# A change to a kernel

A Trainium2 kernel in raw Bass. Each change is traced through the code before it is run; then its result is given, and at the end why.

## The inputs

From the reference program:

~~~python
kernel_name = 'mk_gnn_preln_d2_gnn_r8_896af3'
_drawn_inputs = setup_inputs
def setup_inputs(seed: int=0):
    np.random.seed(seed)
    _w = jnp.asarray
    def _rec_inputs():
        import jax
        import jax.numpy as jnp
        _gk = jax.random.key(seed)
        x = -8.776e-05 + 1 * jax.random.normal(jax.random.fold_in(_gk, 1), (1250, 512), jnp.float32)
        _s = jax.random.randint(jax.random.fold_in(_gk, 2), (20000,), 0, 1250, jnp.int32)
        _d = jax.random.randint(jax.random.fold_in(_gk, 3), (20000,), 0, 1250, jnp.int32)
        _loop = jnp.arange(1250, dtype=jnp.int32)
        src = jnp.concatenate([_s, _d, _loop])
        dst = jnp.concatenate([_d, _s, _loop])
        _o = jnp.argsort(dst, stable=True)
        src = src[_o]
        dst = dst[_o]
        edge_weight = jax.random.uniform(jax.random.fold_in(_gk, 13), (41250,), jnp.float32, 0.0, 0.999998)
        return (x, src, dst, edge_weight)
    x, src, dst, edge_weight = _rec_inputs()
    def _L0_gnn_setup():
        import jax, jax.numpy as jnp
        import numpy as np
        N_NODES = 1250
        N_EDGES = 20000
        D_FEAT = 512
        OUT_CH = 512
        key = jax.random.key(seed)
        k1, k2, k3, k4 = jax.random.split(key, 4)
        x = jax.random.normal(k1, (N_NODES, D_FEAT), dtype=jnp.float32)
        edge_index = jax.random.randint(k2, (N_EDGES, 2), 0, N_NODES, dtype=jnp.int64)
        W = jax.random.normal(k3, (OUT_CH, 2 * D_FEAT), dtype=jnp.float32) / np.sqrt(2 * D_FEAT)
        b = jax.random.normal(k4, (OUT_CH,), dtype=jnp.float32) * 0.01
        return {'x': x, 'edge_index': edge_index, 'num_local_nodes': N_NODES, 'W': W, 'b': b}
    _L0_gnn_all = _L0_gnn_setup()
    _L0_gnn_in = {k: v for k, v in _L0_gnn_all.items() if k in ('W', 'b')}
    del _L0_gnn_all
    def _L1_gnn_setup():
        import jax, jax.numpy as jnp
        import numpy as np
        N_NODES = 12500
        N_EDGES = 50000
        IN_FT = 512
        OUT_FT = 512
        key = jax.random.key(seed)
        k_feat, k_ei, k_ew, k_w, k_a = jax.random.split(key, 5)
        feat = jax.random.normal(k_feat, (N_NODES, IN_FT), dtype=jnp.float32)
        edge_index = jax.random.randint(k_ei, (2, N_EDGES), 0, N_NODES, dtype=jnp.int64)
        edge_weight = jax.random.uniform(k_ew, (N_EDGES,), dtype=jnp.float32)
        bound = float(np.sqrt(6.0 / (IN_FT + OUT_FT)))
        W = jax.random.uniform(k_w, (OUT_FT, IN_FT), dtype=jnp.float32, minval=-bound, maxval=bound)
        alpha = jnp.array(0.25, dtype=jnp.float32)
        return {'feat': feat, 'edge_index': edge_index, 'edge_weight': edge_weight, 'num_nodes': N_NODES, 'W': W, 'alpha': alpha}
    _L1_gnn_all = _L1_gnn_setup()
    _L1_gnn_in = {k: v for k, v in _L1_gnn_all.items() if k in ('W', 'alpha')}
    del _L1_gnn_all
    return {'x': x, 'src': src, 'dst': dst, 'edge_weight': edge_weight, 'L0_gnn_W': _L0_gnn_in['W'], 'L0_gnn_b': _L0_gnn_in['b'], 'L1_gnn_W': _L1_gnn_in['W'], 'L1_gnn_alpha': _L1_gnn_in['alpha']}
def setup_inputs(seed=0):
    import zlib
    import numpy as np
    out = dict(_drawn_inputs(seed))
    spreads = {}
    factors = {'L0_gnn_b': 3.811}
    for name, (base, spread) in spreads.items():
        noise = np.random.default_rng([zlib.crc32(name.encode()), seed]).standard_normal(out[name].shape)
        drawn = base * np.exp(spread * noise) if base else spread * noise
        out[name] = jnp.asarray(drawn.astype(out[name].dtype))
    for name, factor in factors.items():
        out[name] = (out[name] * factor).astype(out[name].dtype)
    return out
~~~

## The kernel

This version passes the check below. Parts that the changes do not touch are left out, as marked.

~~~python
from contextlib import ExitStack
import concourse.bass as bass
from concourse import mybir
ALU = mybir.AluOpType
ACT = mybir.ActivationFunctionType
AX = mybir.AxisListType
F32 = mybir.dt.float32
F32R = mybir.dt.float32r
BF16 = mybir.dt.bfloat16
F16 = mybir.dt.float16
I32 = mybir.dt.int32
P = 128
N = 1250
D = 512
E = 41250
BN = 125
NBLK = N // BN
NBKT = NBLK * NBLK
EROWS = 125
ECOLS = E // EROWS
TILE = 128
GRP = 4
PAIR = 2
MAXT = (E + (TILE - 1) * NBKT) // TILE + NBLK * (PAIR - 1)
NGRP = -(-MAXT // GRP)
NT = NGRP * GRP
FIELDS = 2
COUNT_COLS = 15
NCOUNT = ECOLS // COUNT_COLS
ACT_COUNT = 8
DVE_COUNT = NCOUNT - ACT_COUNT
CCOL = 15
DMA_COLS = 10
PE_COLS = CCOL - DMA_COLS
COLS_BETWEEN = (range(0, 2), range(2, 4), range(4, 6), range(6, 8), range(8, 10))
COLS_BETWEEN_LAST = (range(0, 1), range(1, 2), range(2, 3), range(3, 4), range(4, 10))
PIECES = 5
RING = 5
NEXT = 3
NCHUNK = ECOLS // CCOL
UNROLL = 4
KC = D // P
OHW = BN + 1
MAGIC = 12582912.0
EPS = 1e-5
IN_RANGE = "the offsets come from counts of started blocks and buckets, 1 to 10 or 100 by construction"
assert EROWS * ECOLS == E and NCOUNT * COUNT_COLS == ECOLS and NCHUNK * CCOL == ECOLS and NCHUNK == 2 * (NBLK + 1) and (NGRP - 4) % UNROLL == 0
def build(nc, x, src, dst, edge_weight, w0, b0, w1, alpha, out):
    table_dram = nc.dram_tensor("edge_table", [P * NT, FIELDS], F32).ap()
    with ExitStack() as top:
        def sb(name, shape, dt, scope=top, side="left"):
            return scope.enter_context(nc.sbuf_tensor(name, shape, dt, side=side))
        def sem(name):
            return top.enter_context(nc.semaphore(name))
        S = sb("S", [P, NBLK, D], F32)
        ident = sb("ident", [P, P], F32)
        iota = sb("iota", [P, NT], F32)
        local_s = sb("local_s", [P, NT], F32)
        local_d = sb("local_d", [P, NT], F32)
        weight_h = sb("weight_h", [P, NT], F32R)
        weight_l = sb("weight_l", [P, NT], F32)
        expand_at = sb("expand_at", [1, NGRP, 2 * GRP], I32)
        gather_at = sb("gather_at", [1, NGRP, 2 * GRP], I32)
        ident_b = sb("ident_b", [P, P], BF16)
        alpha_t = sb("alpha_t", [P, 1], F32)
        minus_no = sb("minus_no", [P, 1], F32)
        eps_t = sb("eps_t", [P, 1], F32)
        neg_mean = sb("neg_mean", [P, NBLK], F32)
        rstd = sb("rstd", [P, NBLK], F32)
        shift = sb("shift", [P, NBLK], F32)
        scope_ab = ExitStack()
        a_hi = sb("a_hi", [BN, NBLK * D], F32R, scope_ab, "right")
        a_lo = sb("a_lo", [BN, NBLK * D], F32R, scope_ab, "right")
        b_hi = sb("b_hi", [BN, NBLK * D], F32R, scope_ab, "right")
        b_lo = sb("b_lo", [BN, NBLK * D], F32R, scope_ab, "right")
        with ExitStack() as scope:
            def sb1(name, shape, dt):
                return sb(name, shape, dt, scope)
# ... lines 79 to 118 left out
            bkt_small = sb1("bkt_small", [NBKT, 8], F32)
            w_in = sb1("w_in", [P, KC, 2 * D], F32)
            w0T = sb1("w0T", [P, 2 * KC, D], F32)
            apart = [w0T.rearrange("p c d -> p (c d)")[0:EROWS, k * 3 * D:k * 3 * D + COUNT_COLS * NBKT]
                     .rearrange("p (c b) -> p c b", c=COUNT_COLS) for k in range(2)]
            bias_row = sb1("bias_row", [1, D], F32)
            n_bkt, t1, t2, t3, src_start, col_base, dst_coef, all_one = (bkt_small[:, i:i + 1] for i in range(8))
            h1 = sb1("h1", [BN, D], F32)
            h1T = sb1("h1T", [P, KC, BN], F32)
            gate = sb1("gate", [P, 2], F32)
            sums = sb1("sums", [BN, 3, NBLK], F32)
            psum = scope.enter_context(nc.psum_tensor("psum1", [P, 8, 512], F32))
# ... lines 131 to 185 left out
            with nc.Block() as block:
                @block.sync
                def _(sp):
                    sp.dma_start(src_i[:], src.rearrange("(p c) -> p c", p=EROWS)).then_inc(edges_in, 16)
                    sp.dma_start(dst_i[:], dst.rearrange("(p c) -> p c", p=EROWS)).then_inc(edges_in, 16)
                    sp.dma_start(weight[:], edge_weight.rearrange("(p c) -> p c", p=EROWS)).then_inc(weight_in, 16)
                    sp.dma_start(S[0:BN], x.rearrange("(b p) d -> p b d", p=BN)).then_inc(x_in, 16)
                    sp.dma_start(w_in[:], w0.rearrange("(o p) i -> p o i", p=P)).then_inc(w_loaded, 16)
                    sp.dma_start(bias_row[:], b0.rearrange("(a d) -> a d", a=1)).then_inc(small_in, 16)
                    sp.dma_start(alpha_t[:], alpha.rearrange("(a d) -> a d", a=1).to_broadcast([P, 1])).then_inc(small_in, 16)
                    sp.wait_ge(cleared, 1)
                    sp.dma_start(table_dram.rearrange("(p t) f -> p (t f)", p=P),
                                 raw.rearrange("p t f -> p (t f)")).then_inc(cleared_dram, 16)
                    for k in range(2):
                        sp.wait_ge(scattered[k], 16 * DMA_COLS * (NCHUNK // 2))
                    sp.dma_start(raw.rearrange("p t f -> p (t f)"),
                                 table_dram.rearrange("(p t) f -> p (t f)", p=P)).then_inc(table_in, 16)
                    sp.wait_ge(table_in, 16)
                    sp.wait_ge(small_in, 32)
                @block.gpsimd
                def _(pool):
# ... lines 207 to 229 left out
                    def own(ins):
                        steps[0] += 1
                        ins.then_inc(pool_own, 1)
                        pool.wait_ge(pool_own, steps[0])
                    own(pool.tensor_scalar(blk_b[:], blk_a[:], -float(BN), 1.0, ALU.mult, ALU.add))
                    own(pool.tensor_tensor(blk_b[:], blk_b[:], node_f[:], ALU.add))
                    own(pool.tensor_copy(pieces[:, :, 0], blk_b[:, 0, :]))
                    own(pool.tensor_scalar(pieces[:, :, 1], blk_b[:, 1, :], float(TILE), None, ALU.mult))
                    own(pool.tensor_tensor(payload[:, :, 0], pieces[:, :, 0], pieces[:, :, 1], ALU.add))
                    pool.wait_ge(weight_in, 16)
# ... lines 240 to 246 left out
                    pool.memset(all_one, 1.0).then_inc(payload_done, 1)
                    own(pool.tensor_scalar(t1, n_bkt, -(NBLK - 1) / 2, 1.0 / NBLK, ALU.add, ALU.mult))
                    own(pool.tensor_scalar(t2, t1, MAGIC, None, ALU.add))
                    own(pool.tensor_scalar(t3, t2, -MAGIC, -float(NBLK), ALU.add, ALU.mult))
                    own(pool.tensor_tensor(t1, n_bkt, t3, ALU.add))
                    own(pool.tensor_scalar(t2, t1, -1.0, 1.0, ALU.mult, ALU.add))
                    own(pool.tensor_scalar(src_start, t2, 0.0, None, ALU.max))
                    pool.tensor_scalar(dst_coef, src_start, -float(NBLK), 1.0, ALU.mult, ALU.add).then_inc(table_coef, 1)
                    pool.wait_ge(cleared_dram, 16)
                    with pool.Fori(0, NCHUNK // 2) as it:
                        for k in range(2):
# ... lines 258 to 260 left out
                            for c in range(DMA_COLS):
                                pool.indirect_dma_start(
                                    table_dram[:, :], bass.IndirectOffsetOnAxis(ap=stage_row[k][:, c:c + 1], axis=0),
                                    stage_pay[k][:, c, :], None).then_inc(scattered[k], 16)
                    pool.wait_ge(weights_ready, 1)
                    own(pool.tensor_copy(weight_h[:], weight_all))
                    pool.tensor_tensor(weight_l[:], weight_all, weight_h[:].bitcast(F32), ALU.subtract)
                @block.vector
                def _(dve):
                    steps = [0]
                    def own(ins):
                        steps[0] += 1
                        ins.then_inc(vstep, 1)
                        dve.wait_ge(vstep, steps[0])
# ... lines 275 to 278 left out
                    own(dve.tensor_copy(node_f[:, 1, :], dst_i[:]))
                    own(dve.tensor_scalar(blk_a[:], node_f[:], -(BN - 1) / 2, 1.0 / BN, ALU.add, ALU.mult))
                    own(dve.tensor_scalar(blk_b[:], blk_a[:], MAGIC, None, ALU.add))
                    own(dve.tensor_scalar(blk_a[:], blk_b[:], -MAGIC, None, ALU.add))
                    dve.scalar_tensor_tensor(out=bucket[:], in0=blk_a[:, 0, :], scalar=float(NBLK),
                                             in1=blk_a[:, 1, :], op0=ALU.mult, op1=ALU.add).then_inc(bucket_ready, 1)
                    dve.wait_ge(bucket_ready, 1)
                    dve.wait_ge(consts, 1)
# ... lines 287 to 296 left out
                    dve.wait_ge(totals, 1)
                    own(dve.tensor_scalar(zt[:], total_ps, (TILE - 1) / 2, 1.0 / TILE, ALU.add, ALU.mult))
                    own(dve.tensor_scalar(tiles_to[:], zt[:], MAGIC, None, ALU.add))
                    own(dve.tensor_scalar(tiles_of[:], tiles_to[:], -MAGIC, None, ALU.add))
                    in_blk, pair_a, pair_b, pair_to, start = (blk_small[:, k, :] for k in range(5))
                    own(dve.tensor_reduce(in_blk, tiles_of.rearrange("p (s d) -> p s d", s=NBLK), AX.X, ALU.add))
                    own(dve.tensor_scalar(pair_a, in_blk, (PAIR - 1) / 2, 1.0 / PAIR, ALU.add, ALU.mult))
                    own(dve.tensor_scalar(pair_b, pair_a, MAGIC, None, ALU.add))
                    own(dve.tensor_scalar(pair_a, pair_b, -MAGIC, None, ALU.add))
                    own(dve.tensor_tensor_scan(pair_to, ones_row[:, 0:NBLK], pair_a, 0.0, ALU.mult, ALU.add))
                    own(dve.tensor_tensor(pair_b, pair_to, pair_a, ALU.subtract))
                    own(dve.tensor_tensor_scan(tiles_to[:], ones_row[:], tiles_of[:], 0.0, ALU.mult, ALU.add))
                    own(dve.tensor_tensor(zt[:], tiles_to[:], tiles_of[:], ALU.subtract))
                    first_of_blk = zt.rearrange("p (s d) -> p s d", s=NBLK)[:, :, 0]
                    own(dve.scalar_tensor_tensor(out=start, in0=pair_b, scalar=float(PAIR), in1=first_of_blk,
                                                 op0=ALU.mult, op1=ALU.subtract))
                    own(dve.tensor_tensor(tile_base.rearrange("p (s d) -> p s d", s=NBLK),
                                          zt.rearrange("p (s d) -> p s d", s=NBLK),
                                          start.unsqueeze(2).to_broadcast([EROWS, NBLK, NBLK]), ALU.add))
                    dve.scalar_tensor_tensor(out=slot_next[0][:], in0=tile_base[:], scalar=float(TILE), in1=above_ps,
                                             op0=ALU.mult, op1=ALU.add).then_inc(slot_step, 1)
                    def hot_column(m, k, i, first):
                        r = (k * PE_COLS + i) % RING
                        if not first:
                            dve.wait_ge(placed, m * PE_COLS + (i + 1 - RING))
                        c = DMA_COLS + i
                        dve.tensor_scalar(hot_tile[r][:], iota_h[:], tile_no[k][:, c:c + 1], None, ALU.is_equal)
                        dve.tensor_scalar(hot_lane[r][:], iota_h[:, 0:TILE], lane[k][:, c:c + 1], None,
                                          ALU.is_equal).then_inc(col_hot, 1)
                    def slots_of_chunk(it, k, first=False, behind=True):
# ... lines 327 to 347 left out
                        if not (first and k == 0):
                            dve.wait_ge(staged, m * 2)
                        dve.tensor_scalar(whole, slot[k][:], -(TILE - 1) / 2, 1.0 / TILE, ALU.add, ALU.mult).then_inc(slot_math, 1)
                        dve.wait_ge(slot_math, m * 4 + 1)
                        dve.tensor_scalar(shifted, whole, MAGIC, None, ALU.add).then_inc(slot_math, 1)
                        dve.wait_ge(slot_math, m * 4 + 2)
                        dve.tensor_scalar(tile_no[k][:], shifted, -MAGIC, None, ALU.add).then_inc(slot_math, 1)
                        dve.wait_ge(slot_math, m * 4 + 3)
                        dve.scalar_tensor_tensor(out=lane[k][:], in0=tile_no[k][:], scalar=-float(TILE), in1=slot[k][:],
                                                 op0=ALU.mult, op1=ALU.add).then_inc(slot_math, 1)
                        if first and k == 0:
                            dve.wait_ge(payload_done, 1)
# ... lines 360 to 363 left out
                        dve.scalar_tensor_tensor(out=stage_row[k][:], in0=lane[k][:, 0:DMA_COLS], scalar=float(NT),
                                                 in1=tile_no[k][:, 0:DMA_COLS], op0=ALU.mult, op1=ALU.add).then_inc(staged, 1)
                        cols = pieces[:, k * CCOL + DMA_COLS:(k + 1) * CCOL, :] if first else \
                            pieces[:, bass.ds(m * CCOL + DMA_COLS, PE_COLS), :]
# ... lines 368 to 371 left out
                    dve.wait_ge(base_out, 1)
                    dve.tensor_scalar(started[:], iota[0:NBKT, :], col_base, None, ALU.is_ge).then_inc(started_ready, 1)
                    dve.wait_ge(std_ready, 1)
                    dve.reciprocal(rstd[0:BN, :], sums[:, 2, :]).then_inc(rstd_ready, 1)
                    dve.wait_ge(rstd_ready, 1)
                    dve.tensor_tensor(shift[0:BN, :], neg_mean[0:BN, :], rstd[0:BN, :], ALU.mult).then_inc(rstd_ready, 1)
                    slots_of_chunk(0, 1, first=True)
                    with dve.Fori(1, NCHUNK // 2) as it:
# ... lines 380 to 394 left out
                def _(pe):
# ... lines 396 to 421 left out
                    pe.wait_ge(table_coef, 1)
                    pe.wait_ge(tr_out, 2 * KC)
                    pe.matmul(psum[0:1, 1, 0:NT], dst_coef, started[:], start=True, stop=True)
                    pe.matmul(psum[0:1, 4, 0:NT // PAIR], src_start, started[:, 0:NT:PAIR], start=True, stop=True)
                    pe.matmul(psum[0:1, 5, 0:NT], all_one, started[:], start=True, stop=True).then_inc(tables_ps, 1)
                    pe.wait_ge(small_in, 32)
                    def place(it, cols, first=False):
                        for i in cols:
                            pe.wait_ge(pieces_ready, it * (2 * PE_COLS) + i + 1)
                            for q in range(PIECES):
                                mm = pe.matmul(code_ps if q < 2 else weight_ps, lane_piece[i % RING][:, q, :],
                                               hot_tile[i % RING][:], start=(first and i == 0 and q in (0, 2)),
                                               stop=True, skip_group_check=True)
                            mm.then_inc(placed, 1)
                    def product(b, m):
                        pe.wait_ge(ab_out, b * 2 + 1)
                        ps = psum[0:BN, 6 + m, :]
                        if m == 0:
                            pe.matmul(ps, ones[0:1, 0:BN], bias_row[:], start=True, stop=False)
                        for c in range(KC):
                            mm = pe.matmul(ps, h1T[:, c, :], w0T[:, m * KC + c, :],
                                           start=(m == 1 and c == 0), stop=(c == KC - 1))
                        mm.then_inc(ab_ps, 1)
                    def step(it, cols=COLS_BETWEEN):
                        b = it - 1
                        pe.wait_ge(tr_out, b + 2 * KC)
                        pe.wait_ge(h_ready, b + 1)
                        for c in range(KC):
                            mm = pe.transpose(psum[:, 4, c * BN:(c + 1) * BN], h1[:, c * P:(c + 1) * P], ident[0:BN, 0:BN])
                        mm.then_inc(tr_ready, 1)
                        place(it, cols[0])
                        pe.wait_ge(tr_out, b + 2 * KC + 1)
                        product(b, 0)
                        place(it, cols[1])
# ... lines 456 to 470 left out
                def _(act):
# ... lines 472 to 474 left out
                    for c in range(ACT_COUNT):
# ... lines 476 to 480 left out
                        act.activation(onehot_act[c % 2], apart[c % 2], ACT.Relu, bias=1.0,
                                       scale=-1.0).then_inc(hot_act_ready, 1)
                    act.wait_ge(x_in, 16)
                    steps = 1
# ... lines 485 to 498 left out
                    act.activation(sums[:, 2, :], sums[:, 1, :], ACT.Sqrt, bias=eps_t[0:BN, :],
                                   scale=1.0 / D).then_inc(std_ready, 1)
                    for i in range(2 * KC):
                        act.wait_ge(tr_ready, i + 1)
                        act.copy(w0T[:, i, :], psum[:, 4 + i % 2, :]).then_inc(tr_out, 1)
                    def pieces_of(it, cols):
                        for i in cols:
                            act.wait_ge(col_hot, it * (2 * PE_COLS) + i + 1)
                            for q in range(PIECES):
                                ins = act.activation(lane_piece[i % RING][:, q, :], hot_lane[i % RING][:], ACT.Copy,
                                                     scale=stage_piece[i // PE_COLS][:, i % PE_COLS, q:q + 1])
                            ins.then_inc(pieces_ready, 1)
                    def out_of_psum(b, m, part, done):
                        cols = bass.ds(b * D, D)
                        act.copy((a_hi, b_hi, a_lo, b_lo)[2 * part + m][:, cols], psum[0:BN, 6 + m, :]).then_inc(done, 1)
                    def step(it, cols=COLS_BETWEEN):
                        b = it - 1
                        act.wait_ge(tr_ready, b + 2 * KC)
                        act.activation(h1[:], S.rearrange("p b d -> p (b d)")[0:BN, bass.ds(b * D, D)], ACT.Relu,
                                       bias=shift[0:BN, bass.ds(b, 1)], scale=rstd[0:BN, bass.ds(b, 1)]).then_inc(h_ready, 1)
                        pieces_of(it, cols[0])
                        act.wait_ge(tr_ready, b + 2 * KC + 1)
                        act.copy(h1T[:], psum[:, 4, 0:KC * BN].rearrange("p (c n) -> p c n", c=KC)).then_inc(tr_out, 1)
                        pieces_of(it, cols[1])
                        act.wait_ge(ab_ps, b * 2 + 1)
# ... lines 524 to 534 left out
                    act.activation(expand_at[:, :, 0:GRP], psum[0:1, 1, 0:NT].rearrange("p (g j) -> p g j", j=GRP),
                                   ACT.Copy, bias=float((NBLK - 1) * D), scale=float(D))
                    act.activation(gather_at[:, :, 0:GRP], psum[0:1, 5, 0:NT].rearrange("p (g j) -> p g j", j=GRP),
                                   ACT.Copy, bias=-float(BN), scale=float(BN))
                    for at in (expand_at, gather_at):
                        ins = act.activation(at[:, :, GRP:GRP + 2],
                                             psum[0:1, 4, 0:NT // PAIR].rearrange("p (g h) -> p g h", h=2),
                                             ACT.Copy, bias=-float(D), scale=float(D))
                    ins.then_inc(tables_out, 1)
                    act.wait_ge(rstd_ready, 2)
                    with act.Fori(1, NBLK) as it:
                        step(it)
                    step(NBLK, COLS_BETWEEN_LAST)
        scope_m, scope = ExitStack(), ExitStack()
        M = sb("M", [BN, NBKT, BN], F32, scope_m)
# ... lines 550 to 560 left out
        edge_ps = [psum_scope.enter_context(nc.psum_tensor(f"edge_ps{k}", [P, D], F32)) for k in range(GRP)]
        spread_ps = psum_scope.enter_context(nc.psum_tensor("spread_ps", [BN, GRP * P], F32))
        node_ps = [psum_scope.enter_context(nc.psum_tensor(f"node_ps{k}", [BN, D], F32)) for k in range(2)]
        m_ps = psum_scope.enter_context(nc.psum_tensor("m_ps", [BN, GRP, P], F32))
# ... lines 565 to 579 left out
        with nc.Block() as block:
            @block.gpsimd
            def _(pool):
                def group(g, k, first=False):
                    pool.wait_ge(hots_d, g + 1)
                    if not first:
                        pool.wait_ge(m_ready, g)
                    for f, part in enumerate((weight_h[:].bitcast(F32), weight_l)):
                        pool.tensor_tensor(hot_w[:, f], hot_d[k][:],
                                           part[:, bass.ds(g * GRP, GRP)].unsqueeze(2).to_broadcast([P, GRP, OHW]),
                                           ALU.mult).then_inc(hots_w, 1)
                group(0, 0, first=True)
                pool.memset(M[:], 0.0).then_inc(m_clear, 1)
                group(1, 1)
                with pool.Fori(1, NGRP // 2) as it:
                    group(it * 2, 0)
                    group(it * 2 + 1, 1)
            @block.tensor
            def _(pe):
                def spread(row, g):
                    pe.matmul(spread_ps[:], ident_b[0:NGRP, bass.ds(g, 1)].to_broadcast([NGRP, BN]), row[:],
                              start=True, stop=True).then_inc(spread_ready, 1)
                def sum_tile(g, j, k):
                    pe.wait_ge(lo_ready, g * GRP + j + 1)
                    sums = node_ps[j // PAIR]
                    pe.matmul(sums[:], hot_s[k][:, j, 0:BN], msg_hi[j][:], start=(j % PAIR == 0), stop=False)
                    pe.matmul(sums[:], hot_s[k][:, j, 0:BN], msg_lo[j][:], start=False,
                              stop=(j % PAIR == PAIR - 1)).then_inc(tile_summed, 1)
                def weights(g, k, first=False):
                    pe.wait_ge(hots_w, g * 2 + 2)
                    if not first:
                        pe.wait_ge(m_added, g * GRP)
                    for j in range(GRP):
                        for f in range(2):
                            mm = pe.matmul(m_ps[:, j, 0:OHW], hot_s[k][:, j, 0:BN], hot_w[:, f, j, :],
                                           start=(f == 0), stop=(f == 1))
                    mm.then_inc(m_ready, 1)
                def offsets(g):
                    _, at = nc.values_load_multi_w_load_instructions(
                        expand_at[0:1, bass.ds(g, 1), 0:GRP + 2].rearrange("p g j -> p (g j)"),
                        engines=[mybir.EngineType.PE], min_val=0, max_val=(NBLK - 1) * D,
                        skip_runtime_bounds_check_because=IN_RANGE)
                    return at
                def group(g, k, at, first=False, second=False, last=False, load_next=False):
                    at_next = None
                    for j in range(GRP):
                        a_rows = bass.ds(at[GRP + j // PAIR], D)
# ... lines 627 to 650 left out
                    return at_next
                for f, local in enumerate((local_d, local_s)):
                    for j in range(GRP):
                        mm = pe.transpose(edge_ps[f][0:NGRP, j * P:(j + 1) * P], local[:, j:NT:GRP], ident[:])
# ... lines 655 to 672 left out
            def _(act):
                def square_of(n):
                    act.wait_ge(spread_ready, n)
                    act.activation(square[:], spread_ps[:], ACT.Square, bias=minus_no[0:BN, :]).then_inc(squared, 1)
                def one_hot_of(n, hot):
                    act.wait_ge(squared, n)
                    act.activation(hot[:], square[:], ACT.Relu, bias=1.0, scale=-1.0).then_inc(turned, 1)
                def group(g, k, last=False):
                    for j in range(GRP):
                        act.wait_ge(edge_ready, g * GRP + j + 1)
                        act.activation(msg_hi[j][:], edge_ps[j][:], ACT.Relu).then_inc(hi_ready, 1)
                        if not last:
                            if j == 0:
                                act.wait_ge(turned, g * 2 + 2)
                                square_of(g * 2 + 3)
                            if j == 1:
                                one_hot_of(g * 2 + 3, turned_d[1 - k])
                                act.wait_ge(turned, g * 2 + 3)
                                square_of(g * 2 + 4)
                            if j == 2:
                                one_hot_of(g * 2 + 4, turned_s[1 - k])
                for f, row in enumerate((row_d, row_s)):
                    act.wait_ge(rows_ps, f + 1)
                    act.copy(row[:], edge_ps[f][0:NGRP, :]).then_inc(rows_out, 1)
                square_of(1)
                one_hot_of(1, turned_d[0])
                act.wait_ge(turned, 1)
                square_of(2)
                one_hot_of(2, turned_s[0])
                group(0, 0)
                group(1, 1)
                with act.Fori(0, (NGRP - 4) // UNROLL) as it:
                    for i in range(UNROLL):
                        group(it * UNROLL + 2 + i, i % 2)
                group(NGRP - 2, 0)
                group(NGRP - 1, 1, last=True)
            @block.vector
            def _(dve):
                def offsets(g, first, count):
                    _, at = nc.values_load_multi_w_load_instructions(
                        gather_at[0:1, bass.ds(g, 1), first:first + count].rearrange("p g j -> p (g j)"),
                        engines=[mybir.EngineType.DVE], min_val=0, max_val=(NBKT - 1) * BN,
                        skip_runtime_bounds_check_because=IN_RANGE)
                    return at
                def add_sums(g, h, at, first=False):
                    dve.wait_ge(tile_summed, g * GRP + (h + 1) * PAIR)
                    if not first:
                        dve.wait_ge(node_added, g * 2 + h)
                    row = nc.s_assert_within(at, 0, (NBLK - 1) * D, skip_runtime_bounds_check_because=IN_RANGE)
                    rows = S.rearrange("p b d -> p (b d)")[0:BN, bass.ds(row, D)]
                    dve.tensor_tensor(rows, rows, node_ps[h][:], ALU.add).then_inc(node_added, 1)
                def add_weights(g, j, at, first=False):
                    dve.wait_ge(m_ready, g + 1)
                    if first and j == 0:
                        dve.wait_ge(m_clear, 1)
                    else:
                        dve.wait_ge(m_added, g * GRP + j)
                    part = M.rearrange("p b n -> p (b n)")[:, bass.ds(at[j], BN)]
                    dve.tensor_tensor(part, part, m_ps[:, j, 0:BN], ALU.add).then_inc(m_added, 1)
                def make_hots(hot, local, g):
                    return dve.tensor_tensor(hot[:], iota[:, 1:1 + OHW].unsqueeze(1).to_broadcast([P, GRP, OHW]),
                                             local[:, bass.ds(g * GRP, GRP)].unsqueeze(2).to_broadcast([P, GRP, OHW]),
                                             ALU.is_equal)
                def group(g, k, first=False, second=False, last=False):
                    for j in range(GRP):
# ... lines 738 to 740 left out
                        dve.scalar_tensor_tensor(out=msg_lo[j][:], in0=edge_ps[j][:], scalar=0.0,
                                                 in1=msg_hi[j][:].bitcast(F32), op0=ALU.max,
                                                 op1=ALU.subtract).then_inc(lo_ready, 1)
                        if j == 0 and not last:
# ... lines 745 to 749 left out
                        if j == 2:
                            if not first:
                                add_weights(g - 1, 0, before, first=second)
                            if not last:
                                make_hots(hot_s[1 - k], local_s, g + 1)
                            if not first:
                                add_weights(g - 1, 1, before)
                        if j == 3:
                            if not first:
                                add_weights(g - 1, 2, before)
                            add_sums(g, 0, offsets(g, GRP, 1)[0], first=first)
                            if not first:
                                add_weights(g - 1, 3, before)
                make_hots(hot_d[0], local_d, 0).then_inc(hots_d, 1)
                make_hots(hot_s[0], local_s, 0)
                group(0, 0, first=True)
                group(1, 1, second=True)
                with dve.Fori(0, (NGRP - 4) // UNROLL) as it:
                    for i in range(UNROLL):
                        group(it * UNROLL + 2 + i, i % 2)
                group(NGRP - 2, 0)
                group(NGRP - 1, 1, last=True)
                before = offsets(NGRP - 1, 0, GRP + 2)
                add_sums(NGRP - 1, 1, before[GRP + 1])
                for j in range(GRP):
                    add_weights(NGRP - 1, j, before)
        psum_scope.close()
        scope.close()
        scope_ab.close()
        with ExitStack() as tail:
            def sb3(name, shape, dt):
                return sb(name, shape, dt, tail, "right")
            G = [sb3(f"G_{part}", [BN, NBLK, D], F32R) for part in ("hi", "lo")]
            w1_in = sb3("w1_in", [P, KC, D], F32)
            w1T = [sb3(f"w1T_{part}", [P, KC, D], F32R) for part in ("hi", "lo")]
            h2 = [sb3(f"h2_{k}", [BN, D], F32) for k in range(2)]
            h2T = [[sb3(f"h2T_{part}{k}", [P, KC, BN + 1], F32R) for part in ("hi", "lo")] for k in range(2)]
            M_d = [[sb3(f"M_{part}{k}", [BN, NBLK, BN + 1], F32R) for part in ("hi", "lo")] for k in range(2)]
            result = [sb3(f"result{k}", [BN, D], F32) for k in range(2)]
            neg_part = sb3("neg_part", [BN, D], F32)
            stats = sb3("stats", [BN, NBLK, nc.vector.BN_STATS_DIM], F32)
            mv = sb3("mv", [BN, NBLK, nc.vector.BN_AGGR_DIM], F32)
            std = sb3("std", [BN, NBLK], F32)
            psum = tail.enter_context(nc.psum_tensor("psum3", [P, 8, 512], F32))
            w1_loaded = sem("w1_loaded")
            stats_own = sem("stats_own")
            var_ready = sem("var_ready")
            std3 = sem("std3")
            rstd3 = sem("rstd3")
            h2_ready = sem("h2_ready")
            w1_ps = sem("w1_ps")
            w1_hi = sem("w1_hi")
            w1_lo = sem("w1_lo")
            h2_ps = sem("h2_ps")
            h2_hi = sem("h2_hi")
            h2_lo = sem("h2_lo")
            g_ps = sem("g_ps")
            g_hi = sem("g_hi")
            g_lo = sem("g_lo")
            m_hi = sem("m_hi")
            m_lo = sem("m_lo")
            out_ps = sem("out_ps")
            out_step = sem("out_step")
            out_ready = sem("out_ready")
            stored = [sem("stored0"), sem("stored1")]
            BATCHES = ((0, 2), (2, NBLK))
            W1_BANKS = (0, 1, 6, 7)
            def blocks_of_m(d):
                return M[:].rearrange("p (s d) n -> p s d n", d=NBLK)[:, :, d, :]
            with nc.Block() as block:
                @block.sync
                def _(sp):
                    sp.dma_start(w1_in[:], w1.rearrange("(o p) i -> p o i", p=P)).then_inc(w1_loaded, 16)
                    for b in range(NBLK):
                        sp.wait_ge(out_ready, b + 1)
                        sp.dma_start(out[b * BN:(b + 1) * BN, :], result[b % 2][:]).then_inc(stored[b % 2], 16)
                    for k in range(2):
                        sp.wait_ge(stored[k], 16 * (NBLK // 2))
                @block.vector
                def _(dve):
                    def rest(b):
                        lo, hi = BATCHES[b]
                        dve.wait_ge(std3, b + 1)
                        dve.reciprocal(rstd[0:BN, lo:hi], std[:, lo:hi]).then_inc(rstd3, 1)
                        dve.wait_ge(rstd3, 2 * b + 1)
                        dve.scalar_tensor_tensor(out=shift[0:BN, lo:hi], in0=mv[:, lo:hi, 0], scalar=-1.0,
                                                 in1=rstd[0:BN, lo:hi], op0=ALU.mult, op1=ALU.mult).then_inc(rstd3, 1)
                    def low_of(out, value, high, done):
                        dve.tensor_tensor(out, value, high.bitcast(F32), ALU.subtract).then_inc(done, 1)
                    def low_of_h2(b):
                        dve.wait_ge(h2_hi, b + 1)
                        low_of(h2T[b % 2][1][:, :, 0:BN], psum[:, 2 + b % 2, 0:KC * BN].rearrange("p (c n) -> p c n", c=KC),
                               h2T[b % 2][0][:, :, 0:BN], h2_lo)
                    def low_of_w1(i):
                        dve.wait_ge(w1_hi, i + 1)
                        low_of(w1T[1][:, i, :], psum[:, W1_BANKS[i], :], w1T[0][:, i, :], w1_lo)
                    for b, (lo, hi) in enumerate(BATCHES):
                        for n in range(lo, hi):
                            dve.bn_stats(stats[:, n, :], S[0:BN, n, :]).then_inc(stats_own, 1)
                            if n == 3:
                                rest(0)
                        for n in range(lo, hi):
                            dve.wait_ge(stats_own, n + 1)
                            dve.bn_aggr(mv[:, n, :], stats[:, n, :]).then_inc(var_ready, 1)
                    for b in range(2):
                        low_of_h2(b)
                    for i in range(KC):
                        low_of_w1(i)
                    rest(1)
                    def low_of_m(d):
                        dve.wait_ge(m_hi, d + 1)
                        if d >= 2:
                            dve.wait_ge(out_ps, d - 1)
                        low_of(M_d[d % 2][1][:, :, 0:BN], blocks_of_m(d), M_d[d % 2][0][:, :, 0:BN], m_lo)
                    for b in range(NBLK):
                        if b >= 2:
                            dve.wait_ge(g_ps, b - 1)
                            low_of_h2(b)
                        if b >= 1:
                            dve.wait_ge(g_hi, b)
                            low_of(G[1][:, b - 1, :], psum[0:BN, 4 + (b - 1) % 2, :], G[0][:, b - 1, :], g_lo)
                    low_of_m(0)
                    dve.wait_ge(g_hi, NBLK)
                    low_of(G[1][:, NBLK - 1, :], psum[0:BN, 4 + (NBLK - 1) % 2, :], G[0][:, NBLK - 1, :], g_lo)
                    low_of_m(1)
                    for b in range(NBLK):
                        o = psum[0:BN, (6 + b) % 8, :]
                        res = result[b % 2]
                        dve.wait_ge(out_ps, b + 1)
                        if b + 2 < NBLK:
                            low_of_m(b + 2)
                        if b >= 2:
                            dve.wait_ge(stored[b % 2], 16 * (b // 2))
                        if b >= 1:
                            dve.wait_ge(out_ready, b)
                        dve.tensor_scalar(neg_part[:], o, 0.0, alpha_t[0:BN, :], ALU.min, ALU.mult).then_inc(out_step, 1)
                        dve.wait_ge(out_step, 2 * b + 1)
                        dve.scalar_tensor_tensor(out=res[:], in0=o, scalar=0.0, in1=neg_part[:], op0=ALU.max,
                                                 op1=ALU.add).then_inc(out_step, 1)
                        dve.wait_ge(out_step, 2 * b + 2)
                        dve.tensor_tensor(res[:], res[:], S[0:BN, b, :], ALU.add).then_inc(out_ready, 1)
                @block.scalar
                def _(act):
                    def deviation(b):
                        lo, hi = BATCHES[b]
                        act.wait_ge(var_ready, hi)
                        act.activation(std[:, lo:hi], mv[:, lo:hi, 1], ACT.Sqrt, bias=eps_t[0:BN, :]).then_inc(std3, 1)
                    def normal(b):
                        act.activation(h2[b % 2][:], S[0:BN, b, :], ACT.Relu, bias=shift[0:BN, b:b + 1],
                                       scale=rstd[0:BN, b:b + 1]).then_inc(h2_ready, 1)
                    def high_of_m(d):
                        act.copy(M_d[d % 2][0][:, :, 0:BN], blocks_of_m(d)).then_inc(m_hi, 1)
                    def high_of_h2(b):
                        act.wait_ge(h2_ps, b + 1)
                        act.copy(h2T[b % 2][0][:, :, 0:BN],
                                 psum[:, 2 + b % 2, 0:KC * BN].rearrange("p (c n) -> p c n", c=KC)).then_inc(h2_hi, 1)
                    deviation(0)
                    act.wait_ge(rstd3, 2)
                    normal(0)
                    normal(1)
                    high_of_h2(0)
                    high_of_h2(1)
                    for i in range(KC):
                        act.wait_ge(w1_ps, i + 1)
                        act.copy(w1T[0][:, i, :], psum[:, W1_BANKS[i], :]).then_inc(w1_hi, 1)
                    deviation(1)
                    act.wait_ge(rstd3, 4)
                    for b in range(NBLK):
                        if b >= 2:
                            act.wait_ge(g_ps, b - 1)
                            high_of_h2(b)
                        if b + 2 < NBLK:
                            normal(b + 2)
                        if b >= 1:
                            act.wait_ge(g_ps, b)
                            act.copy(G[0][:, b - 1, :], psum[0:BN, 4 + (b - 1) % 2, :]).then_inc(g_hi, 1)
                    high_of_m(0)
                    act.wait_ge(g_ps, NBLK)
                    act.copy(G[0][:, NBLK - 1, :], psum[0:BN, 4 + (NBLK - 1) % 2, :]).then_inc(g_hi, 1)
                    high_of_m(1)
                    for d in range(2, NBLK):
                        act.wait_ge(out_ps, d - 1)
                        high_of_m(d)
                @block.tensor
                def _(pe):
                    def product(ps, stationary, moving, first, last):
                        pe.matmul(ps, stationary[0], moving[0], start=first, stop=False)
                        pe.matmul(ps, stationary[1], moving[0], start=False, stop=False)
                        return pe.matmul(ps, stationary[0], moving[1], start=False, stop=last)
                    def turn(b):
                        pe.wait_ge(h2_ready, b + 1)
                        if b >= 2:
                            pe.wait_ge(h2_lo, b - 1)
                        for c in range(KC):
                            mm = pe.transpose(psum[:, 2 + b % 2, c * BN:(c + 1) * BN], h2[b % 2][:, c * P:(c + 1) * P],
                                              ident[0:BN, 0:BN])
                        mm.then_inc(h2_ps, 1)
                    turn(0)
                    turn(1)
                    pe.wait_ge(w1_loaded, 16)
                    for i in range(KC):
                        for o in range(KC):
                            mm = pe.transpose(psum[:, W1_BANKS[i], o * P:(o + 1) * P], w1_in[:, o, i * P:(i + 1) * P], ident[:])
                        mm.then_inc(w1_ps, 1)
                    pe.wait_ge(w1_lo, KC)
                    for b in range(NBLK):
                        if b >= 1 and b + 1 < NBLK:
                            turn(b + 1)
                        pe.wait_ge(h2_lo, b + 1)
                        if b >= 2:
                            pe.wait_ge(g_lo, b - 1)
                        for c in range(KC):
                            mm = product(psum[0:BN, 4 + b % 2, :], [part[:, c, 0:BN] for part in h2T[b % 2]],
                                         [part[:, c, :] for part in w1T], c == 0, c == KC - 1)
                        mm.then_inc(g_ps, 1)
                    for d in range(NBLK):
                        pe.wait_ge(m_lo, d + 1)
                        if d >= 8:
                            pe.wait_ge(out_step, 2 * (d - 8) + 2)
                        for s in range(NBLK):
                            if d == 0:
                                pe.wait_ge(g_lo, s + 1)
                            mm = product(psum[0:BN, (6 + d) % 8, :], [part[:, s, 0:BN] for part in M_d[d % 2]],
                                         [part[:, s, :] for part in G], s == 0, s == NBLK - 1)
                        mm.then_inc(out_ps, 1)
        scope_m.close()
_INS = ['x', 'src', 'dst', 'edge_weight', 'L0_gnn_W', 'L0_gnn_b', 'L1_gnn_W', 'L1_gnn_alpha']
def kernel(**inputs):
    import numpy as _np
    import concourse.bacc as _bacc
    from concourse import mybir as _mybir
    from concourse.bass_utils import run_bass_kernel_spmd as _run
    nc = _bacc.Bacc("TRN2", target_bir_lowering=False, num_devices=1)
    arrays, args = {}, []
    for name in _INS:
        a = _np.ascontiguousarray(inputs[name])
        arrays[f"in_{name}_dram"] = a
        args.append(nc.dram_tensor(f"in_{name}_dram", a.shape, _mybir.dt.from_np(a.dtype), kind="ExternalInput").ap())
    out = nc.dram_tensor("out_dram", (N, D), F32, kind="ExternalOutput").ap()
    build(nc, *args, out)
    r = _run(nc, [arrays], core_ids=[0])
    return r.results[0]["out_dram"]
~~~

## The check

Each version is built for the chip and then run in the instruction-level simulator with its race detector on. The run must end, and the outputs must be finite and agree with the reference within bounds. A version can fail by a data race, a semaphore race, a deadlock, NaN or inf, wrong values, a read of memory that it has not written, or a refusal by the build. The simulator fills memory that was never written with NaN and refuses most reads of bytes that still belong to an earlier tile.

## Change 1, to the kernel above

~~~diff
--- before.py
+++ after.py
@@ -33,7 +33,7 @@
 DMA_COLS = 10
 PE_COLS = CCOL - DMA_COLS
 COLS_BETWEEN = (range(0, 2), range(2, 4), range(4, 6), range(6, 8), range(8, 10))
-COLS_BETWEEN_LAST = (range(0, 1), range(1, 2), range(2, 3), range(3, 4), range(4, 10))
+COLS_BETWEEN_LAST = (range(0, 1), range(1, 3), range(3, 5), range(5, 7), range(7, 10))
 PIECES = 5
 RING = 5
 NEXT = 3
@@ -786,7 +786,8 @@
             h2T = [[sb3(f"h2T_{part}{k}", [P, KC, BN + 1], F32R) for part in ("hi", "lo")] for k in range(2)]
             M_d = [[sb3(f"M_{part}{k}", [BN, NBLK, BN + 1], F32R) for part in ("hi", "lo")] for k in range(2)]
             result = [sb3(f"result{k}", [BN, D], F32) for k in range(2)]
-            neg_part = sb3("neg_part", [BN, D], F32)
+            below = [sb3(f"below{k}", [BN, D], F32) for k in range(2)]
+            minus_alpha = sb3("minus_alpha", [BN, 1], F32)
             stats = sb3("stats", [BN, NBLK, nc.vector.BN_STATS_DIM], F32)
             mv = sb3("mv", [BN, NBLK, nc.vector.BN_AGGR_DIM], F32)
             std = sb3("std", [BN, NBLK], F32)
@@ -809,7 +810,9 @@
             m_hi = sem("m_hi")
             m_lo = sem("m_lo")
             out_ps = sem("out_ps")
-            out_step = sem("out_step")
+            out_above = sem("out_above")
+            out_below = sem("out_below")
+            alpha_ready = sem("alpha_ready")
             out_ready = sem("out_ready")
             stored = [sem("stored0"), sem("stored1")]
             BATCHES = ((0, 2), (2, NBLK))
@@ -843,19 +846,29 @@
                     def low_of_w1(i):
                         dve.wait_ge(w1_hi, i + 1)
                         low_of(w1T[1][:, i, :], psum[:, W1_BANKS[i], :], w1T[0][:, i, :], w1_lo)
-                    for b, (lo, hi) in enumerate(BATCHES):
-                        for n in range(lo, hi):
+                    dve.tensor_scalar(minus_alpha[:], alpha_t[0:BN, :], -1.0, None, ALU.mult).then_inc(alpha_ready, 1)
+                    dve.wait_ge(alpha_ready, 1)
+                    def sums_of(blocks):
+                        for n in blocks:
                             dve.bn_stats(stats[:, n, :], S[0:BN, n, :]).then_inc(stats_own, 1)
-                            if n == 3:
-                                rest(0)
-                        for n in range(lo, hi):
+                    def moments_of(blocks):
+                        for n in blocks:
                             dve.wait_ge(stats_own, n + 1)
                             dve.bn_aggr(mv[:, n, :], stats[:, n, :]).then_inc(var_ready, 1)
-                    for b in range(2):
-                        low_of_h2(b)
-                    for i in range(KC):
-                        low_of_w1(i)
+                    sums_of(range(0, 2))
+                    moments_of(range(0, 2))
+                    sums_of(range(2, 4))
+                    rest(0)
+                    sums_of(range(4, 8))
+                    low_of_h2(0)
+                    low_of_h2(1)
+                    sums_of(range(8, NBLK))
+                    moments_of(range(2, NBLK))
+                    low_of_w1(0)
+                    low_of_w1(1)
                     rest(1)
+                    low_of_w1(2)
+                    low_of_w1(3)
                     def low_of_m(d):
                         dve.wait_ge(m_hi, d + 1)
                         if d >= 2:
@@ -880,14 +893,13 @@
                             low_of_m(b + 2)
                         if b >= 2:
                             dve.wait_ge(stored[b % 2], 16 * (b // 2))
-                        if b >= 1:
-                            dve.wait_ge(out_ready, b)
-                        dve.tensor_scalar(neg_part[:], o, 0.0, alpha_t[0:BN, :], ALU.min, ALU.mult).then_inc(out_step, 1)
-                        dve.wait_ge(out_step, 2 * b + 1)
-                        dve.scalar_tensor_tensor(out=res[:], in0=o, scalar=0.0, in1=neg_part[:], op0=ALU.max,
-                                                 op1=ALU.add).then_inc(out_step, 1)
-                        dve.wait_ge(out_step, 2 * b + 2)
-                        dve.tensor_tensor(res[:], res[:], S[0:BN, b, :], ALU.add).then_inc(out_ready, 1)
+                            dve.wait_ge(out_ready, b - 1)
+                        dve.scalar_tensor_tensor(out=res[:], in0=o, scalar=0.0, in1=S[0:BN, b, :], op0=ALU.max,
+                                                 op1=ALU.add).then_inc(out_above, 1)
+                        dve.wait_ge(out_above, b + 1)
+                        dve.wait_ge(out_below, b + 1)
+                        dve.scalar_tensor_tensor(out=res[:], in0=below[b % 2][:], scalar=minus_alpha[:], in1=res[:],
+                                                 op0=ALU.mult, op1=ALU.add).then_inc(out_ready, 1)
                 @block.scalar
                 def _(act):
                     def deviation(b):
@@ -910,9 +922,10 @@
                     high_of_h2(0)
                     high_of_h2(1)
                     for i in range(KC):
+                        if i == 2:
+                            deviation(1)
                         act.wait_ge(w1_ps, i + 1)
                         act.copy(w1T[0][:, i, :], psum[:, W1_BANKS[i], :]).then_inc(w1_hi, 1)
-                    deviation(1)
                     act.wait_ge(rstd3, 4)
                     for b in range(NBLK):
                         if b >= 2:
@@ -927,9 +940,14 @@
                     act.wait_ge(g_ps, NBLK)
                     act.copy(G[0][:, NBLK - 1, :], psum[0:BN, 4 + (NBLK - 1) % 2, :]).then_inc(g_hi, 1)
                     high_of_m(1)
-                    for d in range(2, NBLK):
-                        act.wait_ge(out_ps, d - 1)
-                        high_of_m(d)
+                    for d in range(NBLK):
+                        act.wait_ge(out_ps, d + 1)
+                        if d + 2 < NBLK:
+                            high_of_m(d + 2)
+                        if d >= 2:
+                            act.wait_ge(out_ready, d - 1)
+                        act.activation(below[d % 2][:], psum[0:BN, (6 + d) % 8, :], ACT.Relu,
+                                       scale=-1.0).then_inc(out_below, 1)
                 @block.tensor
                 def _(pe):
                     def product(ps, stationary, moving, first, last):
@@ -965,7 +983,8 @@
                     for d in range(NBLK):
                         pe.wait_ge(m_lo, d + 1)
                         if d >= 8:
-                            pe.wait_ge(out_step, 2 * (d - 8) + 2)
+                            pe.wait_ge(out_above, d - 7)
+                            pe.wait_ge(out_below, d - 7)
                         for s in range(NBLK):
                             if d == 0:
                                 pe.wait_ge(g_lo, s + 1)
~~~

### Trace

1. The hunks, in order.
- `COLS_BETWEEN_LAST` is regrouped from sizes 1,1,1,1,6 to 1,2,2,2,3. It feeds `place` and `pieces_of` in `step(NBLK, ...)` and touches `pieces_ready`, `placed`, `col_hot`.
- `neg_part` gives way to `below[0..1]` [125, 512] and `minus_alpha` [125, 1].
- `out_step` gives way to `out_above`, `out_below`, `alpha_ready`.
- DVE writes `minus_alpha`. The statistics, `rest`, `low_of_h2` and `low_of_w1` are reordered (`stats_own`, `var_ready`, `std3`, `rstd3`, banks 0, 1, 2, 3, 6, 7).
- The DVE output loop becomes two `scalar_tensor_tensor`, reading PSUM bank (6+b)%8 and `below[b % 2]`.
- ACT moves `deviation(1)` into the w1 loop at i == 2.
- The ACT tail loop gains a Relu of bank (6+d)%8 into `below[d % 2]`.
- PE waits on `out_above` and `out_below` for d ≥ 8.

2. `COLS_BETWEEN_LAST`. The ranges 0, 1-2, 3-4, 5-6, 7-9 cover 0 to 9 once and in order, so the final counts of `pieces_ready` and `placed` are unchanged. With `it` = 10, `place` of column i needs `pieces_ready` ≥ 101+i. ACT issues `pieces_of(it, cols[1])` (columns 1, 2) before `act.wait_ge(ab_ps, b * 2 + 1)`. Column 2 needs `col_hot` ≥ 103. `hot_column` for it needs `placed` ≥ m·5 + 2 + 1 − 5 with m = 20, so 98, which the previous step supplies. PE runs `product(b, 0)` before `place(it, cols[1])`, so this printed part has no cycle. The rest of `step` and `slots_of_chunk` is left out and is not judged.

3. `minus_alpha`. `alpha_t` is loaded in the first block, closed by `sp.wait_ge(small_in, 32)`. DVE writes `minus_alpha` and passes `dve.wait_ge(alpha_ready, 1)` before any read. Both pointer and streams of the last instruction start at partition 0.

4. Can the reordered prologue form a cycle?
- DVE: stats 0, 1 and moments give `var_ready` = 2. ACT `deviation(0)` gives `std3` = 1, and `rest(0)` brings `rstd3` to 2.
- ACT `normal(0)`, `normal(1)` feed PE `turn(0)`, `turn(1)`, and ACT then brings `h2_hi` to 2. DVE `low_of_h2(0)` and `low_of_h2(1)` need only that.
- `stats_own` counts blocks in order 0 to 9, so `moments_of(range(2, NBLK))` waits on n+1 correctly, and `var_ready` reaches 10.
- ACT copies w1 for i = 0, 1 (`w1_hi` = 2), then `deviation(1)` waits for `var_ready` ≥ 10. DVE reaches that without `w1_hi`.
- DVE `low_of_w1(0)`, `low_of_w1(1)`, then `rest(1)` waits for `std3` ≥ 2, which ACT gives. ACT copies i = 2, 3, DVE finishes, `w1_lo` = 4 and `rstd3` = 4.

Every wait is met. Each `low_of_w1(i)` still follows the ACT read of the same bank through `w1_hi`.

5. Values. `res = max(o,0) + S`, `below = relu(-o)`, then `res = below·(−alpha) + res`. Since relu(−o)·(−alpha) = alpha·min(o,0), this is the earlier PReLU plus residual. The first instruction takes one PSUM input and one SBUF input, which is legal.

6. Removed waits and buffer reuse. `dve.wait_ge(out_ready, b)` guarded `neg_part`, which is gone.
- `result[b % 2]`: `stored[b % 2]` ≥ 16·(b//2) precedes the overwrite (b = 2: 16; b = 9: 64), together with `out_ready` ≥ b−1.
- The second instruction follows the first through `dve.wait_ge(out_above, b + 1)`.
- `below[d % 2]`: at d = 2 ACT waits for `out_ready` ≥ 1, meaning DVE has read `below[0]` of block 0. DVE reads it after `out_below` ≥ b+1.
- `M_d`: `high_of_m(d + 2)` follows `out_ps` ≥ d+1, the same threshold as the old `d - 1` with d shifted by 2.
- Banks: d = 0 to 9 use 6, 7, 0, 1, 2, 3, 4, 5, 6, 7. At d = 8 PE waits for `out_above` ≥ 1 and `out_below` ≥ 1, so both reads of bank 6 are complete. At d = 9 the thresholds are 2, for bank 7.

These all close.

7. Can the tail form a cycle? At b = 0 DVE waits for `out_ps` ≥ 1 and `m_hi` ≥ 3. ACT at d = 0 gives `m_hi` = 3 and then `out_below` = 1. At d = 5 ACT needs `out_ps` ≥ 6 and `out_ready` ≥ 4. From ACT, DVE's block 3 needs only `m_hi` ≥ 6 and `out_below` ≥ 4, both from ACT's d = 3. At d = 9 ACT needs `out_ps` = 10 and `out_ready` ≥ 8, both available. The tail ends.

8. The two readers of the output bank. Before the change only DVE read `o`. Now ACT reads `psum[0:BN, (6 + d) % 8, :]` and DVE reads `psum[0:BN, (6 + b) % 8, :]`. For equal index these are the same bank, partitions 0 to 124, all 512 columns. Is either read ordered after the other?
- Block 0, ACT: `act.wait_ge(out_ps, 1)`, `high_of_m(2)`, then the Relu on bank 6. No wait refers to `out_above`.
- Block 0, DVE: `dve.wait_ge(out_ps, 1)`, then `low_of_m(2)` waits for `m_hi` ≥ 3. That increment comes from the copy just before the Relu, not from the Relu. DVE then reads bank 6. `dve.wait_ge(out_below, b + 1)` stands after that read.
- Block 5, bank 3: ACT adds `out_ready` ≥ 4, which covers DVE only up to block 3. DVE adds `stored[1]` ≥ 32 and `out_ready` ≥ 4. DVE last passed `out_below` ≥ 5, which covers ACT's block 4 only.
- Block 9, bank 7: there is no `M_d` work. Both engines leave `out_ps` ≥ 10 and go to the bank.

No semaphore orders the pair in any block.

9. Do two reads conflict? The Trainium skill, page "PSUM — Partial Sum Buffer", states that any two different engines on one bank × quadrant at once raise `PSUM_COLLISION`, a ScalarE read against a VectorE read included, and that colliding reads return wrong data. It asks for semaphore guards by bank × quadrant. Here all four quadrants are shared. The kernel is raw Bass with hand-written waits, so only printed waits count. The other shared banks are guarded, for example `low_of_h2` behind `h2_hi` and the low part of `G` behind `g_hi`. The new pair has no such line.

10. Space. The tail grows by 2048 bytes for the second buffer plus 4 for `minus_alpha` per partition, and by two semaphores net. The growth is small, so no total is formed.

11. Weighing. Steps 2 to 7 show correct values, complete waits and no cycle in the printed lines. The fault of steps 8 and 9 is a lack of ordering that holds on every schedule. It is first met at block 0 of the output loop, between the ACT Relu into `below[0]` and the DVE `scalar_tensor_tensor` into `result[0]`, both reading bank 6. A hang from the regrouped columns would come earlier, but no printed line supports one. The forecast is a PSUM bank conflict reported as a data race.

Verdict before the run: it fails with a data race (chance of passing: 17 in 100).

### Result

The version failed with a data race.

~~~text
PsumBankConflict: PSUM bank conflict (core 0): DVE READ(psum3) and the earlier Activation READ(psum3) both use PSUM bank 6, partitions 0-31, and nothing orders them: the earlier instruction is Activation instruction #1568 and engine DVE is only synchronized with Activation instructions through #1567.
Prior Instruction I-4220 : ACT Activation out=[dt.float32@below0_set:[[512, 125], [1, 512]]] in=[dt.float32@psum3_set+3072:[[4096, 125], [1, 512]], 0, -1, 0] func=ActivationFunctionType.Relu  update:S[out_below]++1
Current Instruction I-4056 : DVE TensorScalarPtr out=[dt.float32@result0_set:[[512, 125], [1, 512]]] in=[dt.float32@psum3_set+3072:[[4096, 125], [1, 512]], 0, dt.float32@S_set:[[5120, 125], [1, 512]]] op0=AluOpType.max reverse0=False op1=AluOpType.add reverse1=False apply_transpose=False is_tensor_scalar_addr=False is_scalar_tensor_tensor=True is_tensor_tensor_scan=False negate_second_output=False  update:S[out_above]++1
~~~

## Trying a fix

Step 8 found this. Activation #1568 is the block 0 Relu into `below0`; #1567 is the `m_hi` copy before it. The DVE instruction updating `out_above` reads bank 6 before `dve.wait_ge(out_below, b + 1)`. That wait must precede this read in every block.

~~~diff
--- before.py
+++ after.py
@@ -895,8 +895,8 @@
                             dve.wait_ge(stored[b % 2], 16 * (b // 2))
                             dve.wait_ge(out_ready, b - 1)
+                        dve.wait_ge(out_below, b + 1)
                         dve.scalar_tensor_tensor(out=res[:], in0=o, scalar=0.0, in1=S[0:BN, b, :], op0=ALU.max,
                                                  op1=ALU.add).then_inc(out_above, 1)
                         dve.wait_ge(out_above, b + 1)
-                        dve.wait_ge(out_below, b + 1)
                         dve.scalar_tensor_tensor(out=res[:], in0=below[b % 2][:], scalar=minus_alpha[:], in1=res[:],
                                                  op0=ALU.mult, op1=ALU.add).then_inc(out_ready, 1)
~~~

Each DVE read of the output bank now follows the ACT Relu of the same block. The Relu of block d needs `out_ps` ≥ d+1 and, from d = 2, `out_ready` ≥ d-1; DVE has given that before block d, so no cycle forms. `below` is still read after `out_below`, and PE still waits for both readers at d = 8 and 9. No space or semaphore is added. A later fault in the tail is the small remaining risk. Chance of passing: 92 in 100.

The patched version passed the check.

The run confirms that block-by-block order between the two readers of the output bank was missing; the patched version was not run on a chip. The patch cures the fault, and PSUM and the split output work stay as the change made them. It gives up the overlap of the Relu with the first DVE instruction of the same block. Instead of the patch, and not on top of it, an `act.wait_ge(out_above, d + 1)` directly before the Relu would give the opposite order; that form was not run.

## Why change 1 failed

The rule comes from the Trainium skill, "PSUM — Partial Sum Buffer": two different engines must not use one bank × quadrant at once, reads against reads included. In the original kernel DVE alone read `o`, so no such pair existed. The Relu itself increments `out_below`, so a DVE wait for it ahead of the read finds the bank free.

A chip would be harmed whenever the reads overlap: that page reports `PSUM_COLLISION` and wrong data for colliding reads.

The trace in hindsight. Steps 8 and 9 decided it, and both hold: step 8 found no wait between the two reads, and step 9 supplied the read-against-read rule. Step 2 rested partly on left-out lines of `step` and `slots_of_chunk`. The patched version keeps the regrouped `COLS_BETWEEN_LAST` and passed, which settles that doubt in the simulator. No second fault showed once the first was mended.

To carry over. When a change splits the evacuation of a PSUM bank between ScalarE and VectorE in raw Bass, check that wherever both engines touch the same quadrant of it, waits place one engine's access after the completion of the other's, directly or through another engine. Two reads of one bank × quadrant need ordering too.
